# A change to a kernel

A Trainium2 kernel in raw Bass. Each change is traced through the code before it is run; then its result is given, and at the end why.

## The inputs

From the reference program:

~~~python
kernel_name = 'mk_xattn_ffn_d2_seqx_r8_d02bc0'
~~~

The reference program's inputs, by name, type and shape:

~~~text
x: float32 [64, 64, 256]
ctx_2048: float32 [64, 64, 256]
L0_xattn_Wq: float32 [64, 64]
L0_xattn_bq: float32 [64]
L0_xattn_Wk: float32 [64, 64]
L0_xattn_bk: float32 [64]
L0_xattn_Wv: float32 [64, 64]
L0_xattn_bv: float32 [64]
L0_xattn_Wo: float32 [64, 64]
L0_xattn_bo: float32 [64]
L0_ffn_W_router: float32 [256, 64]
L0_ffn_W_gate: float32 [64, 256, 96]
L0_ffn_W_up: float32 [64, 256, 96]
L0_ffn_W_down: float32 [64, 96, 256]
L1_xattn_Wq: float32 [64, 64]
L1_xattn_bq: float32 [64]
L1_xattn_Wk: float32 [64, 64]
L1_xattn_bk: float32 [64]
L1_xattn_Wv: float32 [64, 64]
L1_xattn_bv: float32 [64]
L1_ffn_router_weight: float32 [256, 64]
L1_ffn_gate_proj: float32 [64, 256, 96]
L1_ffn_up_proj: float32 [64, 256, 96]
L1_ffn_down_proj: float32 [64, 96, 256]
~~~

## The kernel

This version passes the check below. Parts that the changes do not touch are left out, as marked.

~~~python
from contextlib import ExitStack
import numpy as np
import concourse.bass as bass
from concourse import mybir
F32 = mybir.dt.float32
BF16 = mybir.dt.bfloat16
I32 = mybir.dt.int32
U32 = mybir.dt.uint32
ALU = mybir.AluOpType
ACT = mybir.ActivationFunctionType
AX = mybir.AxisListType
P = 128
B, C, T = 64, 64, 256
NH, HC = 8, 8
PAIRS = B // 2
TOKENS = B * C
E, I, K = 64, 96, 8
CAP = 2 * (512 * K) // E
TILES0 = TOKENS * K // P + E
UNITS = 16
GROUPS = 4
TERMS_Q = ((0, 3), (1, 2), (2, 1))
TERMS_K = ((0, 3), (0, 2), (0, 1))
MAXROW = 48
SCALE = float(HC) ** -0.5
EPS = 1e-5
MAGIC = 1597463007.0
LISTLEN = E * TOKENS
WIDTH = 2 * 2 * I + T
EARLY = 16
LAG = dict(load=0, comb=1, front=2, stack=3, smax=4, attn=5, back=6, route=7, place=8, post=9)
STEPS = PAIRS + LAG["post"]
LOOP0, LOOPN = 10, 7
PEELED = 6
# ... lines 35 to 46 stand in the diff
        self.L, self.s0, self.it = layer, s0, it
    def on(self, stage):
        return 0 <= self.s0 - LAG[stage] < PAIRS
    def buf(self, stage):
        return (self.s0 - LAG[stage]) % NB
    def pair(self, stage):
        return self.s0 - LAG[stage] + self.it * 3
    def n(self, stage, per=1, extra=None):
        t0 = self.s0 - LAG[stage] + PAIRS * self.L
        extra = per if extra is None else extra
        return self.it * (3 * per) + (per * t0 + extra)
    def nbuf(self, stage, per=16):
        b = self.buf(stage)
        uses = len([t for t in range(PAIRS) if t % NB == b])
        t0 = self.s0 - LAG[stage]
        return self.it * per + per * (uses * self.L + t0 // NB + 1)
    def n1(self, stage, per=1, extra=None):
        extra = per if extra is None else extra
        return self.it * (3 * per) + (per * (self.s0 - LAG[stage]) + extra)
    def nbuf1(self, stage, per=16):
        return self.it * per + per * ((self.s0 - LAG[stage]) // NB + 1)
    def before(self, item):
        names = [name for name, _ in MISC[self.L]]
        i = names.index(item)
        bank, s = i % 2, self.s0
        while s >= 0:
            i -= 2
            if i < 0:
                i, s = i + len(names), s - 1
            if 0 <= s - LAG[MISC[self.L][i][1]] < PAIRS and s >= 0:
                return bank, MISC[self.L][i], Step(self.L, s, self.it)
        return bank, None, None
def steps(layer, engine, body):
    for s in range(LOOP0):
        body(Step(layer, s))
    with engine.Fori(0, LOOPN) as it:
        for c in range(NB):
            body(Step(layer, LOOP0 + c, it))
    for s in range(LOOP0 + NB * LOOPN, STEPS):
        body(Step(layer, s))
def row(t, n=P):
    return bass.ds(t * n, n)
def build(nc, x, ctx, tables, wts, out):
    stack = ExitStack()
    with stack:
# ... lines 92 to 110 left out
        ones = sb("ones", [P, P], BF16)
        tri = sb("tri", [P, P], BF16)
# ... lines 113 to 139 left out
        wbd = [{n: ab(f"proj_{n}0", [P, P]) for n in "qrksvo"}, wbd1]
# ... lines 141 to 143 left out
        ctx_t = [ab(f"ctx{b}", [P, T]) for b in range(NB)]
# ... lines 145 to 175 left out
        mask = [ab(f"mask{b}", [P, E], BF16) for b in range(NB)]
# ... lines 177 to 180 left out
        place = ab("place", [P, E])
# ... lines 182 to 225 left out
        d_x, d_ctx, d_xres = sems("d_x"), sems("d_ctx"), sems("d_xres")
# ... lines 227 to 233 left out
        s_qp, s_kp, s_qr, s_kr, s_qk = (sem(n) for n in ("s_qp", "s_kp", "s_qr", "s_kr", "s_qk"))
        s_p1, s_rem, s_p2, s_p3 = (sem(n) for n in ("s_p1", "s_rem", "s_p2", "s_p3"))
# ... lines 236 to 243 left out
        s_top, s_topf, s_ntop, s_mask, s_rkp = (sem(n) for n in ("s_top", "s_topf", "s_ntop", "s_mask", "s_rkp"))
# ... lines 245 to 265 left out
        def hold(eng, semaphore, value):
            wait(eng, semaphore, value)
            if not isinstance(value, int):
                eng.sem_inc(s_held, 1)
        def uses_of(b):
            return len([t for t in range(PAIRS) if t % NB == b])
        def last(st, stage, per=1, back=1):
            return st.n(stage, per, per * (1 - back))
        def lastbuf(st, stage, per=16):
            return st.nbuf(stage, per) - per
        FREE = dict(mT0=s_mrow[0], mT1=s_mrow[1], V=s_v, OT0=s_nrm[0], OT1=s_nrm[1], Q=s_qr, K=s_kr,
                    NT=s_nt, WO=s_x1, XT=s_xT, LG=s_logit, RK=s_tot, LIST=s_list)
        def bank(pe, st, item):
            at, before, then = st.before(item)
            if before:
                name, stage = before
                if name == "LIST":
                    pe.wait_ge(s_list, then.n1(stage))
                elif name == "NT" and st.L == 1:
# ... lines 285 to 294 left out
        def item_bank(L, name):
            return [n for n, _ in MISC[L]].index(name) % 2
        FLAG = dict(idx=0, gather=4, X=8, GU=9, H=10, D=11)
        JOBS = (TILES0, E)
        class Slot:
            def __init__(self, layer, s0, it=0):
                self.L, self.s0, self.it = layer, s0, it
            def on(self, stage):
                return 0 <= self.s0 - FLAG[stage] < JOBS[self.L]
            def job(self, stage):
                return self.s0 - FLAG[stage] + self.it * FB
            def buf(self, stage, n=FB):
                return (self.s0 - FLAG[stage]) % n
            def n(self, stage, back=0):
                return self.it * FB + (self.s0 - FLAG[stage] + 1 - back + (JOBS[0] if self.L else 0))
            def nbuf(self, stage, back=0):
                return self.it * 16 + 16 * ((self.s0 - FLAG[stage]) // FB + 1 - back
                                            + (JOBS[0] // FB if self.L else 0))
            def nbuf0(self, stage, back=0):
                return self.it * 16 + 16 * ((self.s0 - FLAG[stage]) // FB + 1 - back)
        def slots(layer, eng, body, look_up=None, before=None, aside=None):
            def group(first, n, it=0, beside=True):
                table = look_up(Slot(layer, first, it)) if look_up else None
                for c in range(n):
                    body(Slot(layer, first + c, it), table)
# ... lines 320 to 327 left out
            start, count = PEELED, JOBS[layer] // FB - PEELED
# ... lines 329 to 334 left out
            end = JOBS[layer] + FLAG["D"]
            for s in range(JOBS[layer], end, FB):
                group(s, min(FB, end - s), 0, False)
        def look_up(engine, column, first_stage, last_stage):
            def read(st):
# ... lines 340 to 348 left out
                return {lo + i: value for i, value in enumerate(values)}
            return read
        def load_weights(eng, layer, e):
            at = E - 1 - e
            eng.dma_start(wt[:, at, 0:4 * I], wts["gu"][layer][:, e, :]).then_inc(d_w[e // FB], 16)
            eng.dma_start(wt[0:I, at, 4 * I:WIDTH], wts["dn"][layer][:, e, :]).then_inc(d_w[e // FB], 16)
# ... lines 355 to 366 left out
        def _(sp):
# ... lines 368 to 387 left out
            def body(st):
                L = st.L
                if st.on("load"):
                    b, t = st.buf("load"), st.pair("load")
                    hold(sp, s_xn, last(st, "load", back=NB))
                    sp.dma_start(xin[b][:, :], (x, x1_d)[L][row(t), :]).then_inc(d_x[b], 16)
                if st.on("attn"):
                    b, t = st.buf("attn"), st.pair("attn")
                    hold(sp, s_x1, last(st, "attn", back=NB))
                    if L == 1:
                        hold(sp, d_x2[b], st.nbuf1("attn"))
# ... lines 399 to 403 left out
                if st.on("attn"):
                    b = st.buf("attn")
                    hold(sp, s_mrow[1], st.n("attn"))
# ... lines 407 to 415 left out
                if st.on("comb"):
                    b, t = st.buf("comb"), st.pair("comb")
                    hold(sp, s_vp, last(st, "comb", back=NB))
                    sp.dma_start(ctx_t[b][:, :], ctx[row(t), :]).then_inc(d_ctx[b], 16)
                if st.on("stack"):
                    b = st.buf("stack")
                    hold(sp, s_st, last(st, "stack", UNITS, back=NB))
                    hold(sp, d_parts[b], st.nbuf("stack"))
# ... lines 424 to 437 left out
                if st.on("route") and L == 0:
                    b, t = st.buf("route"), st.pair("route")
                    hold(sp, s_xr, st.n("route"))
# ... lines 441 to 445 left out
                if st.on("smax"):
                    b = st.buf("smax")
                    hold(sp, s_mrow[0], st.n("smax"))
# ... lines 449 to 471 left out
        def _(pool):
# ... lines 473 to 484 left out
            g.affine_select(out=tri[:, :], in_=one_row[:, 0:P], compare_op=ALU.is_gt, fill=0.0,
# ... lines 486 to 491 left out
            def body(st):
                L = st.L
                if st.on("place"):
                    b = st.buf("place")
                    hit = eq[:, :, :] if L == 0 else hote[:, 0, :, :]
                    hold(pool, s_eq, st.n("place"))
                    hold(pool, s_place, st.n("place"))
                    hold(pool, s_posf, last(st, "place"))
                    g.tensor_tensor(hot[:, :, :], hit, over_k(place), ALU.mult).then_inc(s_hot, 1)
                    if L == 1:
                        g.tensor_scalar(hote[:, 1, :, :], hit, part1[:, 0:1], None, ALU.mult).then_inc(s_hote, 1)
                if L == 1 and st.on("load"):
                    b = st.buf("load")
                    hold(pool, s_posb, st.n1("load"))
                    for k in range(K):
                        if st.s0 > LAG["load"]:
                            hold(pool, s_comb, st.n1("load", K, k + 1 - K))
                        g.indirect_dma_start(yg[:, k, :], None, y0_d[:, :],
                                             bass.IndirectOffsetOnAxis(posb[b][:, k:k + 1], 0)).then_inc(d_yg, 16)
                if L == 0 and st.on("post"):
                    b = st.buf("post")
                    hold(pool, s_posi, st.n1("post"))
                    for k in range(K):
                        g.indirect_dma_start(list_d[:, :], bass.IndirectOffsetOnAxis(posi[b][:, k:k + 1], 0),
                                             toki[b][:, 0:1], None).then_inc(d_list[b], 16)
                if st.on("front"):
                    b = st.buf("front")
                    if L == 0:
                        hold(pool, s_qr, st.n("front"))
                        hold(pool, s_kr, st.n("front"))
                        g.tensor_tensor(qk[b][:, :, :], rope[:, 0, :, :], rope[:, 1, :, :], ALU.add).then_inc(s_qk, 1)
# ... lines 523 to 529 stand in the diff
                    hold(pool, s_rem, st.n("front"))
                    g.tensor_tensor(parts[b][:, :, 2, :], rem[:, :, :], parts[b][:, :, 1, :], ALU.subtract).then_inc(s_p3, 1)
            def slot_body(st, table):
                L = st.L
                if st.on("gather"):
                    b = st.buf("gather")
                    if L == 0:
                        hold(pool, d_idx[b], st.nbuf0("gather"))
                    else:
                        hold(pool, s_idx, st.n("gather") - JOBS[0])
                    hold(pool, s_xp, st.n("gather", FB))
                    if L == 1:
                        hold(pool, s_wcol, st.n("gather", FB) - JOBS[0])
                    g.indirect_dma_start(xg[b][:, 0:(T, T + E)[L]], None, xn_d[L][:, :],
                                         bass.IndirectOffsetOnAxis(idx[b][:, 0:1], 0)).then_inc(d_xg[b], 16)
                if st.on("D") and L == 1:
                    b = st.buf("D")
                    hold(pool, s_y, st.n("D"))
                    hold(pool, d_acc, (st.job("D")) * 16)
                    g.indirect_dma_start(out[:, :], bass.IndirectOffsetOnAxis(idx_s[b][:, 0:1], 0),
                                         y[b], None, compute_op=ALU.add).then_inc(d_acc, 16)
            for L in range(2):
                if L == 1:
                    barrier(pool, 4)
                steps(L, pool, body)
                if L == 0:
                    for b in range(NB):
                        pool.wait_ge(d_list[b], 16 * K * uses_of(b))
                barrier(pool, 2 + 3 * L)
                if L == 1:
# ... lines 560 to 565 left out
        def _(act):
            a = nc.scalar
            barrier(act, 1)
            def body(st):
                L = st.L
                def o_out(stage, q):
                    if not st.on(stage):
                        return
                    act.wait_ge(s_pv, st.n(stage, 4, q + 1))
                    if q == 0:
                        wait(act, s_ot[1], last(st, stage))
                    a.copy(osb[:, q, :], psO[:, (q % 2) * T:(q % 2 + 1) * T]).then_inc(s_oev, 1)
                def max_rows(stage, h):
                    act.wait_ge(s_mT[h], st.n(stage))
                    wait(act, d_max[h][(st.s0 - LAG[stage] - 1) % NB], Step(L, st.s0 - 1, st.it).nbuf(stage, 32)
                         if st.s0 - 1 >= LAG[stage] else 0)
                    a.copy(mrow[h][:, :], psM[item_bank(L, f"mT{h}")][0:32, 0:P]).then_inc(s_mrow[h], 1)
                for u in range(UNITS):
                    if u == 15 and st.s0 < EARLY // 2:
                        for e in (2 * st.s0, 2 * st.s0 + 1):
                            load_weights(act, L, e)
                    if st.on("attn"):
                        act.wait_ge(s_st, st.n("attn", UNITS, u + 1))
                        if u % 4 == 0:
                            wait(act, s_pv, st.n("attn", 4, u // 4 - 2))
                        gr = (4 * (st.s0 - LAG["attn"]) + u // 4) % 3
                        ring = u % 2
                        a.activation(prob[gr][:, u % 4, :], psE[ring][:, :], ACT.Exp, scale=SCALE).then_inc(s_exp, 1)
                    if u == 0:
                        o_out("back", 2)
                    if u == 4:
                        o_out("back", 3)
                    if u == 8:
                        o_out("attn", 0)
                    if u == 12:
# ... lines 601 to 607 stand in the diff
                    if u == 6 and st.on("front"):
                        b = st.buf("front")
                        wait(act, s_qp, last(st, "front", back=NB))
                        a.activation(xn[b][:, :], (xin, x2)[L][b][:, :], ACT.Identity, bias=rstd[:, 1, 0:1],
                                     scale=rstd[:, 0, 0:1]).then_inc(s_xn, 1)
                    if u == 6 and st.on("route"):
                        b = st.buf("route")
                        wait(act, d_xn[b], lastbuf(st, "route"))
                        a.activation(xr[b][:, 0:T], x1[b][:, :], ACT.Identity, bias=rstd[:, 1, 1:2],
                                     scale=rstd[:, 0, 1:2]).then_inc(s_xr, 1)
                    if u == 4 and st.on("smax"):
                        b = st.buf("smax")
                        act.wait_ge(s_vp, st.n("smax"))
                        wait(act, s_pv, last(st, "smax", 4, back=NB))
                        a.copy(v[b][:, :, :, 0:HC],
                               psM[item_bank(L, "V")][:, 0:2 * P].rearrange("p (s h c) -> p s h c", s=2, c=HC))\
# ... lines 624 to 630 stand in the diff
                        b = st.buf("front")
                        act.wait_ge(s_rem, st.n("front"))
                        a.copy(parts[b][:, :, 1, :], rem[:, :, :]).then_inc(s_p2, 1)
                    if u == 1 and st.on("place"):
                        b = st.buf("place")
                        act.wait_ge(s_ntop, st.n("place"))
                        wait(act, s_wk if L == 0 else s_wall, st.n1("place", 1, 0))
                        if L == 0:
# ... lines 639 to 651 stand in the diff
                                     bias=bias[:, 7:8]).then_inc(s_nt, 1)
                    if u == 11 and st.on("route"):
                        act.wait_ge(s_xtp, st.n("route"))
                        wait(act, s_lgp, last(st, "route"))
                        a.copy(xT[:, :, :].rearrange("p c t -> p (c t)"), psM[item_bank(L, "XT")][:, 0:2 * P]).then_inc(s_xT, 1)
                    if u == 13 and st.on("route"):
                        act.wait_ge(s_lgp, st.n("route"))
                        wait(act, s_mask, last(st, "route"))
                        wait(act, s_ex, last(st, "route"))
                        a.copy(logit[:, :], psM[item_bank(L, "LG")][:, 0:E]).then_inc(s_logit, 1)
            def slot_body(st, table):
                if isinstance(st.it, int) and st.s0 < E - EARLY:
                    load_weights(act, st.L, st.s0 + EARLY)
                if st.on("X"):
                    act.wait_ge(s_xp, st.n("X"))
                    wait(act, s_gup, st.n("X", 2))
                    a.copy(xgT[st.buf("X", 2)][:, :, :].rearrange("p c t -> p (c t)"),
                           psS[st.buf("X", 2)][:, 0:2 * P]).then_inc(s_xgT, 1)
                if st.on("GU"):
                    act.wait_ge(s_gup, st.n("GU"))
                    wait(act, s_hid, st.n("GU", 2))
                    a.activation(sil[st.buf("GU", 2)][:, :], psE[st.buf("GU", 2)][:, 0:I], ACT.Silu).then_inc(s_sil, 1)
                if st.on("D") and st.L == 0:
                    act.wait_ge(s_yp, st.n("D"))
                    wait(act, d_y[st.buf("D")], st.nbuf0("D", 1))
                    a.copy(y[st.buf("D")], psM[st.buf("D", 2)][:, 0:T]).then_inc(s_y, 1)
            for L in range(2):
                if L == 1:
                    barrier(act, 4)
                steps(L, act, body)
# ... lines 682 to 685 left out
        def _(dve):
# ... lines 687 to 714 left out
            v_.memset(ones[:, :], 1.0)
            v_.memset(id_acc[:, :], 0.0)
            v_.memset(tok0[:, :], 0.0)
            for w in wbd:
# ... lines 719 to 734 left out
            for i, (L, n) in enumerate(place_of):
                for b in range(2):
                    rows = slice(C * b, C * b + C)
                    if n in "vo":
                        dst, src = wbd[L][n][rows, C * b:C * b + C], wcmp[rows, i, :]
                    else:
                        dst = wbd[L][n][rows, :].rearrange("p (r b g) -> p r b g", b=2, g=4)[:, :, b, :]
# ... lines 742 to 761 left out
            def body(st):
                L, it = st.L, st.it
                def red(u):
                    b = st.buf("smax")
                    bg, tt = u // 2, u % 2
                    dve.wait_ge(s_score, st.n("smax", UNITS, u + 1))
                    v_.tensor_reduce(mx[b][:, bg // 4, :].rearrange("p (h r) -> p h r", h=2)[:, :, (bg % 4) * 2 + tt],
                                     psS[(UNITS * (st.s0 - LAG["smax"]) + u) % 3][:, :].rearrange("p (h s) -> p h s", h=2), AX.X, ALU.max)\
                      .then_inc(s_max, 1)
                def negate_max(h):
                    b = st.buf("smax")
                    m = mx[b][:, h, :].rearrange("p (h r) -> p h r", h=2)
                    dve.wait_ge(s_max, st.n("smax", UNITS, 8 * h + 8))
                    ch.add(v_.tensor_scalar(mhi[h][:, :, :], m, -1.0, None, ALU.mult), "max")
                def split_max(h):
                    b = st.buf("smax")
                    m = mx[b][:, h, :].rearrange("p (h r) -> p h r", h=2)
                    wait(dve, s_mT[h], last(st, "smax"))
# ... lines 780 to 786 left out
                    ch.add(v_.reciprocal(rec[:, h, :], head_cols(ps, 8, 1).rearrange("p h o -> p (h o)")), f"rec{h}")
                def normalise(h):
                    ps = psM[item_bank(L, f"OT{h}")]
                    wait(dve, s_ntp, last(st, "back"))
                    ch.join(f"rec{h}")
                    r = rec[:, h, :]
                    v_.tensor_tensor(nrm[:, h, :].rearrange("p (h c) -> p h c", c=HC), head_cols(ps, 0, HC),
                                     bass.AP(r.tensor, r.offset, [list(r.ap[0]), [1, UNITS], [0, HC]]),
                                     ALU.mult).then_inc(s_nrm[h], 1)
                def rotate(i):
                    b = st.buf("front")
                    ps = psM[item_bank(0, "QK"[i])]
                    dve.wait_ge((s_qp, s_kp)[i], st.n("front"))
                    wait(dve, s_qk, last(st, "front"))
                    v_.scalar_tensor_tensor(rope[:, 0, i, :], ps[:, 0:T], bias[:, 2 * i:2 * i + 1], cos[:, :],
                                            ALU.add, ALU.mult)
                    v_.scalar_tensor_tensor(rope[:, 1, i, :], ps[:, T:2 * T], bias[:, 2 * i + 1:2 * i + 2], sin[:, :],
                                            ALU.add, ALU.mult).then_inc((s_qr, s_kr)[i], 1)
                for u in range(UNITS):
                    if st.on("smax"):
                        red(u)
                    norms = st.on("front") or st.on("route")
                    if u == 0:
                        if st.on("front"):
                            dve.wait_ge(s_mvx, st.n("front"))
                        if st.on("route"):
                            dve.wait_ge(s_mvr, st.n("route"))
                    if u <= 5 and norms:
                        newton(2 * u)
                    if u == 0 and L == 1 and st.on("load"):
# ... lines 817 to 823 stand in the diff
                        v_.tensor_tensor(place[:, :], psM[item_bank(L, "RK")][:, 0:E], total[:, :], ALU.add)\
                          .then_inc(s_place, 1)
                        dve.wait_ge(s_place, st.n("place"))
                        v_.tensor_tensor(total[:, :], psM[item_bank(L, "RK")][:, E:2 * E], total[:, :], ALU.add)\
                          .then_inc(s_tot, 1)
                    if u == 0 and st.on("place"):
                        b = st.buf("place")
                        dve.wait_ge(s_topf, st.n("place"))
                        if L == 1:
                            wait(dve, s_hote, st.n1("place", 1, 0))
                            wait(dve, s_lsp, st.n1("place", 1, 0))
                        v_.tensor_tensor(eq[:, :, :] if L == 0 else hote[:, 0, :, :], over_k(iota_e), over_e(topf[b]),
                                         ALU.is_equal).then_inc(s_eq, 1)
                    if L == 1 and u < K and st.on("comb"):
                        b = st.buf("comb")
                        if u == 0:
                            dve.wait_ge(d_yg, st.n1("comb", 16 * K))
                            dve.wait_ge(d_x[b], st.nbuf("comb"))
                            wait(dve, d_x2[b], st.nbuf1("comb") - 16)
                        else:
                            dve.wait_ge(s_comb, st.n1("comb", K, u))
                        v_.scalar_tensor_tensor(x2[b][:, :], yg[:, u, :],
                                                w_all[:, bass.ds(st.pair("comb") * K + u, 1)],
                                                (x2 if u else xin)[b][:, :], ALU.mult, ALU.add).then_inc(s_comb, 1)
                    if u == 2 and st.on("place"):
                        dve.wait_ge(s_ex, st.n("place"))
                        if L == 0:
                            ch.add(v_.tensor_reduce(den[:, 0:1], ex[:, 0:K], AX.X, ALU.add), "den")
                        else:
                            ch.add(v_.tensor_tensor(exm[:, :], ex[:, :], mask[st.buf("place")][:, :], ALU.mult), "exm")
                    if u == 3 and st.on("place") and L == 1:
                        ch.join("exm")
                        ch.add(v_.tensor_reduce(den[:, 0:1], exm[:, :], AX.X, ALU.add), "den")
                    if u == 4 and st.on("place"):
                        ch.join("den")
                        ch.add(v_.reciprocal(den[:, 1:2], den[:, 0:1]), "inv")
                    if u == 5 and st.on("place"):
                        b = st.buf("place")
                        ch.join("inv")
                        if L == 0:
                            v_.tensor_scalar(w_all[:, row(st.pair("place"), K)], ex[:, 0:K], den[:, 1:2], None, ALU.mult).then_inc(s_wk, 1)
                        else:
                            v_.tensor_scalar(xr[b][:, T:T + E], exm[:, :], den[:, 1:2], None, ALU.mult)\
                              .then_inc(s_wall, 1)
                    if u == 5 and st.on("back"):
                        invert(0)
                    if u == 6 and st.on("back"):
                        normalise(0)
                        invert(1)
                    if u == 7 and st.on("back"):
                        normalise(1)
                    if u == 6 and st.on("place") and L == 0:
                        b = st.buf("place")
                        hold(dve, d_list[b], st.nbuf1("place", 16 * K) - 16 * K)
                        v_.tensor_scalar(toki[b][:, :], toki[b][:, :], float(NB * P), None, ALU.add)
                    if u < 5 and norms:
                        newton(2 * u + 1)
                    if u == 5 and norms:
# ... lines 882 to 894 stand in the diff
                        wait(dve, d_x1[b], lastbuf(st, "back"))
                        v_.scalar_tensor_tensor(x1[b][:, :], psM[item_bank(1, "NT")][:, 0:T], bias[:, 8:9],
                                                xres[b][:, :], ALU.add, ALU.add).then_inc(s_x1, 1)
                    if u == 8 and st.on("place"):
                        b = st.buf("place")
                        hold(dve, s_hot, st.n("place"))
                        if L == 1:
                            v_.tensor_reduce(posf[b][:, :], hot[:, :, :], AX.X, ALU.add).then_inc(s_posf, 1)
                        else:
                            here = row(st.pair("place"), K)
                            v_.tensor_reduce(place_all[:, here], hot[:, :, :], AX.X, ALU.add).then_inc(s_posf, 1)
                            v_.tensor_copy(top_all[:, here], topf[b][:, :])
                            hold(dve, s_posf, st.n("place"))
                            v_.tensor_copy(posi[b][:, :], place_all[:, here]).then_inc(s_posi, 1)
                    if u == 8 and st.on("smax"):
                        split_max(0)
                    if u == 9 and st.on("place") and L == 1:
                        b = st.buf("place")
# ... lines 913 to 926 stand in the diff
                        ch.add(v_.scalar_tensor_tensor(id_acc[:, :], ps[:, 0:E], tok0[:, 0:1], id_acc[:, :],
                                                       ALU.mult, ALU.add))
                        ch.join()
                        ch.add(v_.tensor_scalar(tok0[:, :], tok0[:, :], float(P), None, ALU.add))
                        v_.tensor_tensor(id_acc[:, :], ps[:, E:2 * E], id_acc[:, :], ALU.add).then_inc(s_list, 1)
                        dve.wait_ge(s_list, st.n1("place"))
                    if u == 13 and st.on("route"):
                        b = st.buf("route")
                        hold(dve, s_logit, st.n("route"))
                        v_.max(top[b][:, :], logit[:, :]).then_inc(s_top, 1)
                    if u == 14 and st.on("route"):
                        b = st.buf("route")
                        hold(dve, s_top, st.n("route"))
                        hold(dve, s_ex, last(st, "route"))
                        v_.max_index(topi[b][:, :], top[b][:, :], logit[:, :])
                        v_.tensor_scalar(ntop[:, :], top[b][:, 0:1], -1.0, None, ALU.mult).then_inc(s_ntop, 1)
                        ch.add(v_.match_replace(rest[:, :], top[b][:, :], logit[:, :], -3.0e38), "rest")
                        ch.join("rest")
                        v_.tensor_tensor(mask[b][:, :], rest[:, :], logit[:, :], ALU.not_equal).then_inc(s_mask, 1)
                        v_.tensor_copy(topf[b][:, :], topi[b][:, :]).then_inc(s_topf, 1)
                    if u == 15 and st.on("smax"):
                        negate_max(1)
                    if u == 14 and st.on("back"):
                        b = st.buf("back")
                        dve.wait_ge(s_x1, st.n("back"))
                        wait(dve, s_xr, last(st, "back"))
                        ch.add(v_.bn_stats(stats[:, 1, :], x1[b][:, :]), "stats1")
                    if u == 15 and st.on("comb"):
                        b = st.buf("comb")
                        if L == 0:
                            dve.wait_ge(d_x[b], st.nbuf("comb"))
# ... lines 958 to 963 left out
                    if u == 15 and st.on("smax"):
                        split_max(1)
                    if u == 15 and st.on("comb"):
                        wait(dve, s_xn, last(st, "comb"))
# ... lines 968 to 1045 left out
            def slot_body(st, table):
                L = st.L
                if L == 1 and st.on("idx"):
                    b = st.buf("idx")
                    hold(dve, d_xg[b], st.nbuf("idx", 1))
                    v_.tensor_copy(idx[b][:, :], idx_e[:, bass.ds(st.job("idx"), 1)]).then_inc(s_idx, 1)
                if L == 1 and st.on("X"):
                    b = st.buf("X")
                    hold(dve, s_y, st.n("X", FB))
                    hold(dve, d_xg[b], st.nbuf("X"))
# ... lines 1056 to 1090 left out
        def _(pe):
            m_ = nc.tensor
            barrier(pe, 1)
            def body(st):
                L = st.L
                def scores(u):
                    b, bg, tt = st.buf("smax"), u // 2, u % 2
                    if u == 0:
                        pe.wait_ge(d_stack[b], st.nbuf("smax", 16 * 14))
                    wait(pe, s_max, st.n("smax", UNITS, u - 2))
                    m_.matmul(psS[(UNITS * (st.s0 - LAG["smax"]) + u) % 3][:, :], q2[b][:, bg, tt * P:(tt + 1) * P], k2[b][:, bg, :],
                              start=True, stop=True).then_inc(s_score, 1)
                def scores_t(u):
                    b, bg, hh = st.buf("attn"), u // 2, u % 2
                    if u % 8 == 0:
                        pe.wait_ge(d_max[u // 8][b], st.nbuf("attn", 32))
                    wait(pe, s_exp, st.n("attn", UNITS, u - 1))
# ... lines 1108 to 1114 left out
                    if not st.on(stage):
                        return
                    b = st.buf(stage)
                    gr = (4 * (st.s0 - LAG[stage]) + q) % 3
                    pe.wait_ge(s_exp, st.n(stage, UNITS, 4 * q + 4))
                    pe.wait_ge(s_v, st.n(stage))
                    wait(pe, s_oev, st.n(stage, 4, q))
                    for i in range(2):
                        for j in range(4):
                            ins = m_.matmul(psO[32 * j:32 * j + 32, (q % 2) * T:(q % 2 + 1) * T],
                                            v[b][:, i, 4 * q + j, :], prob[gr][:, j, i * T:(i + 1) * T],
                                            start=(i == 0), stop=(i == 1))
                    ins.then_inc(s_pv, 1)
                def product(item, stage, ready, terms, done, n=T):
                    for semaphore, value in ready:
                        pe.wait_ge(semaphore, value)
                    ps = bank(pe, st, item)
                    for i, (lhs, rhs) in enumerate(terms):
                        if rhs is None:
                            w = lhs.shape[1] if len(lhs.shape) == 2 else 32
                            ins = m_.transpose(ps[0:w, i * P:(i + 1) * P], lhs, ident[:, :])
                        else:
                            ins = m_.matmul(ps[:, i * n:(i + 1) * n], lhs, rhs, start=True, stop=True)
                    ins.then_inc(done, 1)
                for u in range(UNITS):
                    if st.on("smax"):
                        scores(u)
                    if st.on("attn"):
                        scores_t(u)
                    if u == 3:
# ... lines 1145 to 1153 stand in the diff
                                [(ctx_t[b][:, i * P:(i + 1) * P], wbd[L]["v"][:, :]) for i in range(2)], s_vp, P)
                    if u in (5, 6) and st.on("back"):
# ... lines 1156 to 1172 stand in the diff
                                [(xr[b][:, i * P:(i + 1) * P], None) for i in range(2)], s_xtp)
# ... lines 1174 to 1182 stand in the diff
                        for k in range(K):
                            ins = m_.matmul(ps[:, 0:2 * E], hotr[:, k, :], hote[:, :, k, :],
                                            start=(k == 0), stop=(k == K - 1))
                        ins.then_inc(s_lsp, 1)
                    if u == 13 and st.on("route"):
                        pe.wait_ge(s_xT, st.n("route"))
                        ps = bank(pe, st, "LG")
# ... lines 1190 to 1199 stand in the diff
                    pe.wait_ge(d_xg[b], st.nbuf("X"))
                    for c in range(2):
                        ins = m_.transpose(psS[i][:, c * P:(c + 1) * P], xg[b][:, c * P:(c + 1) * P], ident[:, :])
                    ins.then_inc(s_xp, 1)
                if st.on("GU"):
                    i = st.buf("GU", 2)
                    pe.wait_ge(s_xgT, st.n("GU"))
                    for c in range(2):
                        ins = m_.matmul(psE[i][:, 0:2 * I], xgT[i][:, c, :],
                                        weights_of(st, "GU", table, P, 2 * I * c, 2 * I),
                                        start=(c == 0), stop=(c == 1))
                    ins.then_inc(s_gup, 1)
                if st.on("H"):
                    i = st.buf("H", 2)
                    pe.wait_ge(s_hid, st.n("H"))
                    m_.transpose((psS[2], psO)[i][0:I, 0:P], hid[i][:, :], ident[:, :]).then_inc(s_hp, 1)
                if st.on("D"):
                    i = st.buf("D", 2)
                    pe.wait_ge(s_hT, st.n("D"))
                    wait(pe, s_y, st.n("D", 2))
                    m_.matmul(psM[i][:, 0:T], hT[i][:, :],
                              weights_of(st, "D", table, I, 4 * I, T),
                              start=True, stop=True).then_inc(s_yp, 1)
            def weights_of(st, stage, table, rows, first, n):
                at = E - 1 - st.job(stage) if st.L == 1 else table[st.s0 - FLAG[stage]]
                return wt[0:rows, bass.ds(at, 1), first:first + n].rearrange("p o n -> p (o n)")
            for L in range(2):
                if L == 1:
                    barrier(pe, 4)
                steps(L, pe, body)
                barrier(pe, 2 + 3 * L)
                if L == 0:
# ... lines 1232 to 1236 left out
                    for w, column in enumerate((3, 1)):
# ... lines 1238 to 1257 left out
def kernel(**inputs):
# ... lines 1259 to 1282 left out
    for L, (g, u, d) in enumerate((("L0_ffn_W_gate", "L0_ffn_W_up", "L0_ffn_W_down"),
# ... lines 1284 to 1298 left out
~~~

## The check

Each version is built for the chip and then run in the instruction-level simulator with its race detector on. The run must end, and the outputs must be finite and agree with the reference within bounds. A version can fail by a data race, a semaphore race, a deadlock, NaN or inf, wrong values, a read of memory that it has not written, or a refusal by the build. The simulator fills memory that was never written with NaN and refuses most reads of bytes that still belong to an earlier tile.

## Change 1, to the kernel above

~~~diff
--- before.py
+++ after.py
@@ -35,12 +35,9 @@
 FB = 8
 NB = 3
 MISC = {
-    0: [("mT1", "attn"), ("V", "smax"), ("OT0", "back"), ("OT1", "back"), ("Q", "front"),
-        ("NT", "back"), ("K", "front"), ("XT", "route"), ("mT0", "smax"), ("WO", "back"),
-        ("LG", "route"), ("RK", "route")],
-    1: [("mT1", "attn"), ("V", "smax"), ("OT0", "back"), ("OT1", "back"), ("Q", "front"),
-        ("NT", "back"), ("K", "front"), ("XT", "route"), ("mT0", "smax"), ("LIST", "place"),
-        ("LG", "route"), ("RK", "route")],
+    layer: [("RK", "place"), ("mT1", "attn"), ("K", "front"), ("V", "smax"), ("OT0", "back"), ("OT1", "back"),
+            ("Q", "front"), ("NT", "back"), ("XT", "route"), ("mT0", "smax"), last, ("LG", "route")]
+    for layer, last in enumerate((("WO", "back"), ("LIST", "place")))
 }
 class Step:
     def __init__(self, layer, s0, it=0):
@@ -523,7 +520,7 @@
                         hold(pool, s_qk, st.n("front"))
                     hold(pool, s_p1, st.n("front"))
                     if L == 1:
-                        hold(pool, s_kr, st.n("front"))
+                        hold(pool, s_qr, st.n("front"))
                     hold(pool, s_p3, last(st, "front"))
                     g.tensor_tensor(rem[:, :, :], qk[b][:, :, :], parts[b][:, :, 0, :], ALU.subtract).then_inc(s_rem, 1)
                     hold(pool, s_p2, st.n("front"))
@@ -601,7 +598,7 @@
                         o_out("attn", 1)
                     if u == 1 and st.on("attn"):
                         max_rows("attn", 1)
-                    if u == 11 and st.on("smax"):
+                    if u == 12 and st.on("smax"):
                         max_rows("smax", 0)
                     if u == 6 and (st.on("front") or st.on("route")):
                         act.wait_ge(s_rstd, st.it * 3 + (st.s0 - 1 + L * (STEPS - 4)))
@@ -624,7 +621,7 @@
                          .then_inc(s_v, 1)
                     if u == 12 and st.on("front"):
                         b = st.buf("front")
-                        act.wait_ge(s_qk if L == 0 else s_kr, st.n("front"))
+                        act.wait_ge(s_qk if L == 0 else s_qr, st.n("front"))
                         wait(act, d_parts[b], lastbuf(st, "front"))
                         a.copy(parts[b][:, :, 0, :], qk[b][:, :, :]).then_inc(s_p1, 1)
                     if u == 14 and st.on("front"):
@@ -639,13 +636,13 @@
                             a.activation(ex[:, 0:K], top[b][:, :], ACT.Exp, bias=ntop[:, 0:1]).then_inc(s_ex, 1)
                         else:
                             a.activation(ex[:, :], logit[:, :], ACT.Exp, bias=ntop[:, 0:1]).then_inc(s_ex, 1)
-                    if L == 1 and u in (7, 9) and st.on("front"):
-                        b, i = st.buf("front"), (u - 7) // 2
+                    if L == 1 and u in (4, 9) and st.on("front"):
+                        b, i = st.buf("front"), (9, 4).index(u)
                         act.wait_ge((s_qp, s_kp)[i], st.n("front"))
                         wait(act, s_rem, last(st, "front", back=NB))
                         a.activation(qk[b][:, i, :], psM[item_bank(1, "QK"[i])][:, 0:T], ACT.Identity,
                                      bias=bias[:, 5 + i:6 + i]).then_inc((s_qr, s_kr)[i], 1)
-                    if L == 0 and u == 9 and st.on("back"):
+                    if L == 0 and u == 10 and st.on("back"):
                         act.wait_ge(s_ntp, st.n("back"))
                         wait(act, s_wo, last(st, "back"))
                         a.activation(nt[:, :], psM[item_bank(0, "NT")][:, 0:T], ACT.Identity,
@@ -817,7 +814,7 @@
                         hold(dve, d_yg, st.n1("load", 16 * K, 0) - 32 * K)
                         v_.tensor_copy(posb[st.buf("load")][:, :], row_all[:, row(st.pair("load"), K)])\
                           .then_inc(s_posb, 1)
-                    if u == 0 and st.on("place"):
+                    if u == 1 and st.on("place"):
                         dve.wait_ge(s_rkp, st.n("place"))
                         wait(dve, s_tot, st.n("place", 1, 0))
                         wait(dve, s_hot, last(st, "place"))
@@ -882,13 +879,13 @@
                         ch.join("newton")
                         v_.scalar_tensor_tensor(rstd[:, 1, :], mv[:, :, 0], -1.0, rstd[:, 0, :], ALU.mult, ALU.mult)\
                           .then_inc(s_rstd, 1)
-                    if L == 0 and u == 8 and st.on("front"):
+                    if L == 0 and u == 9 and st.on("front"):
                         rotate(0)
-                    if L == 0 and u == 10 and st.on("front"):
+                    if L == 0 and u == 4 and st.on("front"):
                         rotate(1)
                     if u == 8 and st.on("smax"):
                         negate_max(0)
-                    if L == 1 and u == 8 and st.on("back"):
+                    if L == 1 and u == 10 and st.on("back"):
                         b = st.buf("back")
                         dve.wait_ge(s_ntp, st.n("back"))
                         dve.wait_ge(d_xres[b], st.nbuf("back"))
@@ -913,14 +910,14 @@
                         dve.wait_ge(s_posf, st.n("place"))
                         v_.tensor_tensor(hotr[:, :, :], over_k(iota_r), over_e(posf[b], P), ALU.is_equal)\
                           .then_inc(s_lhs, 1)
-                    if L == 0 and u == 11 and st.on("back"):
+                    if L == 0 and u == 12 and st.on("back"):
                         b = st.buf("back")
                         dve.wait_ge(s_wo, st.n("back"))
                         dve.wait_ge(d_xres[b], st.nbuf("back"))
                         wait(dve, d_x1[b], lastbuf(st, "back"))
                         v_.scalar_tensor_tensor(x1[b][:, :], psM[item_bank(0, "WO")][:, 0:T], bias[:, 4:5], xres[b][:, :],
                                                 ALU.add, ALU.add).then_inc(s_x1, 1)
-                    if L == 1 and u == 12 and st.on("place"):
+                    if L == 1 and u == 13 and st.on("place"):
                         ps = psM[item_bank(1, "LIST")]
                         dve.wait_ge(s_lsp, st.n1("place"))
                         ch.join()
@@ -1145,9 +1142,17 @@
                         values("back", 3)
                     if u in (7, 11, 15):
                         values("attn", (u - 7) // 4)
+                    if u == 0 and st.on("place"):
+                        b = st.buf("place")
+                        product("RK", "place", [(s_mask, st.n("place"))],
+                                [(tri[:, :], mask[b][:, :]), (ones[:, :], mask[b][:, :])], s_rkp, E)
                     if u == 1 and st.on("attn"):
                         product("mT1", "attn", [(s_msp[1], st.n("attn", 2))],
                                 [(msp[1][:, :, :, :].rearrange("p h a r -> p (h a r)"), None)], s_mT[1])
+                    if u == 3 and st.on("front"):
+                        b = st.buf("front")
+                        product("K", "front", [(d_ctx[b], st.nbuf("front"))],
+                                [(wbd[L][n][:, :], ctx_t[b][:, :]) for n in ("ks", "k")[L]], s_kp)
                     if u == 4 and st.on("smax"):
                         b = st.buf("smax")
                         product("V", "smax", [(d_ctx[b], st.nbuf("smax"))],
@@ -1156,17 +1161,13 @@
                         h = u - 5
                         product(f"OT{h}", "back", [(s_oev, st.n("back", 4))],
                                 [(osb[:, q, h * P:(h + 1) * P], None) for q in range(GROUPS)], s_ot[h])
-                    if u == 7 and st.on("front"):
+                    if u == 8 and st.on("front"):
                         b = st.buf("front")
                         product("Q", "front", [(s_xn, st.n("front"))],
                                 [(wbd[L][n][:, :], xn[b][:, :]) for n in ("qr", "q")[L]], s_qp)
-                    if u == 8 and st.on("back"):
+                    if u == 9 and st.on("back"):
                         product("NT", "back", [(s_nrm[0], st.n("back")), (s_nrm[1], st.n("back"))],
                                 [(nrm[:, h, :], None) for h in range(2)], s_ntp)
-                    if u == 9 and st.on("front"):
-                        b = st.buf("front")
-                        product("K", "front", [(d_ctx[b], st.nbuf("front"))],
-                                [(wbd[L][n][:, :], ctx_t[b][:, :]) for n in ("ks", "k")[L]], s_kp)
                     if u == 10 and st.on("route"):
                         b = st.buf("route")
                         product("XT", "route", [(s_xr, st.n("route"))],
@@ -1174,9 +1175,9 @@
                     if u == 11 and st.on("smax"):
                         product("mT0", "smax", [(s_msp[0], st.n("smax", 2))],
                                 [(msp[0][:, :, :, :].rearrange("p h a r -> p (h a r)"), None)], s_mT[0])
-                    if u == 11 and st.on("back") and L == 0:
+                    if u == 12 and st.on("back") and L == 0:
                         product("WO", "back", [(s_nt, st.n("back"))], [(wbd[0]["o"][:, :], nt[:, :])], s_wo)
-                    if u == 11 and st.on("place") and L == 1:
+                    if u == 12 and st.on("place") and L == 1:
                         pe.wait_ge(s_lhs, st.n1("place"))
                         pe.wait_ge(s_hote, st.n1("place"))
                         ps = bank(pe, st, "LIST")
@@ -1190,10 +1191,6 @@
                         for i in range(2):
                             ins = m_.matmul(ps[:, 0:E], xT[:, i, :], wr[L][:, i, :], start=(i == 0), stop=(i == 1))
                         ins.then_inc(s_lgp, 1)
-                    if u == 15 and st.on("route"):
-                        b = st.buf("route")
-                        product("RK", "route", [(s_mask, st.n("route"))],
-                                [(tri[:, :], mask[b][:, :]), (ones[:, :], mask[b][:, :])], s_rkp, E)
             def slot_body(st, table):
                 if st.on("X"):
                     b, i = st.buf("X"), st.buf("X", 2)
~~~

### Trace

1. Diff order.
 - MISC: bank order is rewritten for both layers, and RK moves from stage route to stage place.
 - Pool front, L=1: the wait goes from s_kr to s_qr.
 - ACT: max_rows("smax",0) u11→12; the parts copy waits s_qr in L=1; the L=1 qk writes move from u 7,9 to u 9 (Q) and 4 (K); the L=0 nt write moves 9→10.
 - DVE: place/total u0→1; rotate(0) 8→9; rotate(1) 10→4; L1 x1 8→10; L0 x1 11→12; LIST reader 12→13.
 - PE: RK from route u15 to place u0; K 9→3; Q 7→8; NT 8→9; WO and LIST 11→12.

2. Does PE issue order match MISC? The indices are RK0, mT1 1, K2, V3, OT0 4, OT1 5, Q6, NT7, XT8, mT0 9, WO/LIST 10, LG 11. PE issues at u = 0,1,3,4,5,6,8,9,10,11,12,13 respectively. The order agrees. Bank 0 carries RK, K, OT0, Q, XT, WO/LIST. Bank 1 carries mT1, V, OT1, NT, mT0, LG. Both comprehension entries have 12 items, so parity survives the wrap, and readers take the bank from `item_bank`.

3. Which semaphore frees bank 0 on a middle trip, s=20?
 - RK at u0 waits on WO of s=19, s_x1 (DVE u12 of step 19), or in L1 on s_list (DVE u13).
 - K at u3 waits s_tot, DVE u1.
 - OT0 at u5 waits s_kr, from DVE u4 in L0 or ACT u4 in L1.
 - Q at u8 waits s_nrm[0], DVE u6.
 - XT at u10 waits s_qr, u9.
 - WO/LIST at u12 waits s_xT, ACT u11.

 Every releasing point is earlier than its waiting point.

4. Bank 1. mT1 waits s_logit (ACT u13, step 19). V waits s_mrow[1] (ACT u1). OT1 waits s_v (ACT u4). NT at u9 waits s_nrm[1] (DVE u7). mT0 at u11 waits on NT: s_nt at ACT u10, or in L1 the special case whose body is left out; x1 is written at DVE u10. LG at u13 waits s_mrow[0], ACT u12. No forward wait appears in the printed part.

5. Edges of `before`. At s=2, K finds RK off and nothing at s=1 or 0, so there is no wait. At s=3 it falls back to Q of s=2, s_qr=1. At s=8 RK finds WO of s=7 (7-6=1, on) in L0, and XT of s=7 (pair 0) in L1. In L0 at s=39 RK takes pair 31, and its predecessor is XT of s=38 (pair 31), since WO has 32 and is off. In the loop, s0=10 looks at s=9, where place is pair 1 and on, with `it` carried. The counts hold.

6. RK's operands. mask[b] for pair t is written at step t+7 u14 with s_mask. RK now reads it at t+8 u0 with buf("place") = t%3, after `(s_mask, st.n("place"))`, which is t+1 in L0. The next write of that mask buffer is at t+10 u14, and DVE waits s_rkp at t+8 u1. Closed from both sides.

7. Does the eq write lose a wait? The place block held `wait(dve, s_hot, last(st, "place"))` and formerly preceded eq inside u0. Now eq at u0 comes first, and Pool reads eq in its hot multiply. In L0 eq itself waits only s_topf. For pair t-1, DVE at the previous step's u8 executed `hold(dve, s_hot, st.n("place"))`. That value is exactly last(place) one step later, so Pool's read of eq has finished. In L1 s_hote and s_lsp are waited as well. The place tensor keeps its own s_hot wait at u1. The removed cover is replaced by an older one.

8. rotate(1) before rotate(0). Each carries `wait(dve, s_qk, last(st, "front"))` before writing rope, so the earlier one does not borrow the later one's wait. Pool waits both s_qr and s_kr before reading rope. `red(4)` precedes rotate(1) on DVE and needs scores(4), which PE issues after K at u3. K needs s_tot from DVE u1, already past. No cycle.

9. K at u3 needs ctx_t[b]. SP loads pair t at step t+1 after s_vp of pair t-3, which is V at PE u4 of step t+1. K of pair t reads at step t+2 u3 after d_ctx. At s=20, K needs pair 18, loaded in step 19 after V of pair 15 at step 19 u4. No loop. V (pair 16) is the last reader before reload, and K of that pair was issued earlier; the Trainium skill's TensorE page states that MATMULs complete in program order.

10. L1 qk. `(9, 4).index(u)` gives i=0 at 9 and i=1 at 4. s_kp comes from PE u3, s_qp from PE u8. At ACT u4, o_out needs values("back",3) at PE u3, and the V copy needs PE V at u4, whose bank is freed by ACT u1. Then K is read. Each write waits s_rem three pairs back before overwriting qk[b]. The later writer is now Q, so waiting s_qr covers both writes: ACT is strict FIFO by the skill's PSUM page, and Pool additionally waits s_p1, the ACT copy that follows both.

11. L1 Pool/DVE order. Pool's place block waits s_place from DVE u1. DVE u0 comb waits d_yg, which Pool issued in step s-1's load block, needing DVE through u7 of s-1. Nothing there needs Pool's front of s-1. PE u0 RK needs only mask and s_list of s-1. Acyclic.

12. Late moves. L0 nt: ACT u10 after PE u9, with s_wo last; WO at PE u12; x1 at DVE u12 after red(12), which needs scores(12) at PE u12. bn_stats at u14 waits s_x1. LIST: s_lhs from DVE u9, PE u12, DVE u13 waits s_lsp before max, and PE's LG at u13 does not wait on s_list. `ch.join()` joins everything, and no printed add lies between the two positions. max_rows at ACT u12 comes after mT0 at PE u11, before the parts copy.

13. Weighing. No shape or allocation changes. The riskiest access is the eq write at u0 ahead of the s_hot wait; the u8 hold of the previous step closes it. The next is RK reading mask one step later, closed by s_mask and s_rkp. The remaining doubt is in left-out parts, namely SP's holds and the rest of `bank`. The forecast is that the version passes.

Verdict before the run: it passes the check (chance of passing: 86 in 100).

### Result

The version passed the check.

## Why change 1 passed

A near version failed with a data race:

~~~text
RaceCondition: Single-core race (core 0)
READ(qk0) without proper synchronization with prior op WRITE(qk0) which is Activation instruction #2091, but this READ is only synchronized with Activation instructions through #2090.
Prior Instruction I-6338 : ACT Activation wait:S[s_rem]>=30 out=[dt.float32@qk0_set:[[512, 128], [1, 256]]] in=[dt.float32@psM0_set:[[512, 128], [1, 256]], dt.float32@bias_set+5:[[9, 128], [1, 1]], 1, 0] func=ActivationFunctionType.Identity  update:S[s_qr]++1
Current Instruction I-6341 : ACT TensorCopy wait:S[d_parts0]>=176 out=[dt.bfloat16@parts0_set:[[1536, 128], [768, 2], [1, 256]]] in=[dt.float32@qk0_set:[[512, 128], [1, 512]]]  update:S[s_p1]++1
~~~

From that version to this one:

~~~diff
--- before.py
+++ after.py
@@ -521,5 +521,5 @@
                     hold(pool, s_p1, st.n("front"))
                     if L == 1:
-                        hold(pool, s_kr, st.n("front"))
+                        hold(pool, s_qr, st.n("front"))
                     hold(pool, s_p3, last(st, "front"))
                     g.tensor_tensor(rem[:, :, :], qk[b][:, :, :], parts[b][:, :, 0, :], ALU.subtract).then_inc(s_rem, 1)
@@ -622,5 +622,5 @@
                     if u == 12 and st.on("front"):
                         b = st.buf("front")
-                        act.wait_ge(s_qk if L == 0 else s_kr, st.n("front"))
+                        act.wait_ge(s_qk if L == 0 else s_qr, st.n("front"))
                         wait(act, d_parts[b], lastbuf(st, "front"))
                         a.copy(parts[b][:, :, 0, :], qk[b][:, :, :]).then_inc(s_p1, 1)
~~~

In layer 1 ACT fills both halves of `qk[b]`, and this change reverses the order: `u in (4, 9)` with `(9, 4).index(u)` writes K at u 4 and Q at u 9. PE follows, with K's product at u 3 and Q's at u 8. At u 12 `a.copy(parts[b][:, :, 0, :], qk[b][:, :, :])` reads both halves. The line that keeps it right is `act.wait_ge(s_qk if L == 0 else s_qr, st.n("front"))`: `s_qr` is raised by Q's write, now the later one on the same in-order engine, so the wait covers K's write as well.

The near version still waited on `s_kr`, which K's write raises earlier. Its message shows I-6338, which writes `qk0` from `psM0` and updates `S[s_qr]++1`, as Activation #2091. The copy I-6341 was synchronized only through #2090, so exactly Q's write was uncovered. In the starting kernel Q was written at u 7 and K at u 9, so `s_kr` was then the later signal.

The rule comes from the message: a same-engine read on ACT needs a wait or an explicit drain that covers the last write, and program order is not enough. Pool's wait changed alike, though Pool also holds `s_p1`, which ACT raises only at the copy. Both versions are not run on a chip.

The trace in hindsight. The forecast was right. Step 10 decided it: it notes that "The later writer is now Q, so waiting s_qr covers both writes", which is the point on which the near version failed. Step 13 ranks the eq write as the riskiest access instead; the near run shows that the qk wait is a place that does break, while step 7's closure by the u 8 hold of the previous step stands on recount.

Step 12's "`ch.join()` joins everything" rests on a helper that is not printed, and step 4 leaves the layer 1 NT case open because its body is left out. The pass settles for the simulator the doubts about SP's holds and the rest of `bank`; it settles nothing about the chip.

To carry over. When two writes on one engine that fill one buffer swap order, check that every read of the whole buffer, same-engine reads included, is behind a wait or an explicit drain that covers the write that is now last.
